# A change to a kernel

A Trainium2 kernel in raw Bass. Each change is traced through the code before it is run; then its result is given, and at the end why.

## The inputs

The reference program's inputs, by name, type and shape:

~~~text
L0_attn_a_inputs_q: float32 [8, 512, 256]
L0_attn_a_Wq: float32 [256, 256]
L0_attn_a_bq: float32 [256]
L0_attn_a_Wk: float32 [256, 256]
L0_attn_a_bk: float32 [256]
L0_attn_a_Wv: float32 [256, 256]
L0_attn_a_bv: float32 [256]
L0_attn_a_Wo: float32 [256, 256]
L0_attn_a_bo: float32 [256]
L0_attn_b_in_proj_w: float32 [1024, 256]
L0_attn_b_conv_w: float32 [512, 512, 4]
L0_attn_b_conv_b: float32 [512]
L0_attn_b_dt_w: float32 [512, 512]
L0_attn_b_dt_b: float32 [512]
L0_attn_b_A_log: float32 [512, 16]
L0_attn_b_D: float32 [512]
L0_attn_b_B_w: float32 [16, 512]
L0_attn_b_C_w: float32 [16, 512]
L0_attn_b_out_w: float32 [256, 512]
L0_ffn_Wr: float32 [256, 8]
L0_ffn_br: float32 [8]
L0_ffn_W1: float32 [8, 256, 512]
L0_ffn_b1: float32 [8, 512]
L0_ffn_W2: float32 [8, 512, 256]
L0_ffn_b2: float32 [8, 256]
~~~

## The kernel

This version passes the check below. Parts that the changes do not touch are left out, as marked.

~~~python
from contextlib import ExitStack
import concourse.bass as bass
from concourse import mybir
P = 128
BATCH, SEQ, D = 8, 512, 256
TOK = BATCH * SEQ
NCH = TOK // P
CPB = SEQ // P
KD = D // P
HEAD = 16
E, HID = 8, 512
KH = HID // P
DI, NS, TAPS = 512, 16, 4
KI = DI // P
TILES = NCH + E - 1
PAD = TAPS - 1
LN_EPS, NORM_EPS = 1e-5, 1e-6
F32 = mybir.dt.float32
F32R = mybir.dt.float32r
I32 = mybir.dt.int32
U32 = mybir.dt.uint32
ALU = mybir.AluOpType
ACT = mybir.ActivationFunctionType
AX = mybir.AxisListType
ds = bass.DynSlice
C_ID, C_TRI, C_ONE, C_BLK = 0, P, 2 * P, 3 * P
C_RST = 4 * P
C_THR = C_RST + E * NCH
C_DESC = C_THR + NCH
C_IOTA = C_DESC + E
C_STK = C_IOTA + 40
C_ALL = C_STK + 32
def build(nc, T):
    with ExitStack() as ctx:
        sems = {}
        def S(name):
            if name not in sems:
                sems[name] = ctx.enter_context(nc.semaphore(name))
            return sems[name]
        def sb(name, shape, dt=F32):
            return ctx.enter_context(nc.sbuf_tensor(name, shape, dt))
# ... lines 42 to 48 left out
        blk = cst[:, C_BLK:C_BLK + P]
        tapw = sb("tapw", [P, TAPS, KD, DI])
        zw = sb("zw", [P, KD, DI])
        dtw = sb("dtw", [P, KI, DI])
# ... lines 53 to 63 left out
        AR = 34100
        arena = sb("arena", [P, AR])
        class Space:
            def __init__(self, at):
                self.at = at
            def take(self, n):
                v = arena[:, self.at:self.at + n]
                self.at += n
                assert self.at <= AR, self.at
                return v
# ... lines 74 to 77 left out
        FEED = fs.at
# ... lines 79 to 118 left out
        m_u, m_dt, m_sz = [[s.take(KI * SEQ).rearrange("p (k t) -> p k t", k=KI) for _ in range(2)]
                           for _ in range(3)]
        m_w = s.take(KI * SEQ).rearrange("p (k t) -> p k t", k=KI)
        m_xn = s.take(CPB * D).rearrange("p (c d) -> p c d", c=CPB)
        m_xt = s.take(KD * (SEQ + PAD)).rearrange("p (k t) -> p k t", k=KD)
# ... lines 124 to 126 left out
        m_y = s.take(KI * SEQ).rearrange("p (k t) -> p k t", k=KI)
        m_bc = [sb(f"m_bc{i}", [4 * NS, SEQ], F32R) for i in range(2)]
        ps = [ctx.enter_context(nc.psum_tensor(f"ps{i}", [P, 512], F32)) for i in range(8)]
        xs = nc.dram_tensor("sorted_rows", (TILES * P, D), F32, kind="Internal").ap()
        ys = [nc.dram_tensor(f"sorted_results{r}", (TILES * P, D), F32, kind="Internal").ap() for r in range(2)]
        block = ctx.enter_context(nc.Block())
        def row(c):
            return ds(c, 1) if not isinstance(c, int) else slice(c, c + 1)
        def load_ffn(eng, r):
            for e in range(E):
                eng.dma_start(w1[:, e], T["W1"][e].rearrange("(k p) h -> p k h", p=P)).then_inc(S(f"ld_ffn{r}"), 16)
                eng.dma_start(w2[:, e], T["W2"][e].rearrange("(k p) d -> p k d", p=P)).then_inc(S(f"ld_ffn{r}"), 16)
            eng.dma_start(b2, T["b2"].partition_broadcast(P)).then_inc(S(f"ld_ffn{r}"), 16)
        LD_FFN = 16 * (2 * E + 1)
        @block.sync
        def _(sp):
            xin = T["x"].rearrange("b (c p) d -> p b c d", p=P)
            sp.dma_start(cst[:, :], T["cst"]).then_inc(S("ld_cst"), 16)
            for b in range(BATCH):
                sp.dma_start(x[:, b * CPB:(b + 1) * CPB, :], xin[:, b]).then_inc(S("ld_x"), 16)
            load_ffn(sp, 0)
            sp.wait_ge(S("a_xupd"), BATCH)
            sp.dma_start(ipw, T["ip_x"].rearrange("(k p) d -> p k d", p=P)).then_inc(S("ld_ipw"), 16)
            for k in range(TAPS):
                if k:
                    sp.wait_ge(S("tap_mm"), KD * k)
                sp.dma_start(cw, T["conv"][k].rearrange("(k p) d -> p k d", p=P)).then_inc(S(f"ld_cw{k}"), 16)
            def tiles_loop(r):
                def at(j):
                    return xs[j * P:(j + 1) * P] if isinstance(j, int) else xs[ds(j * P, P)]
                def to(j):
                    return ys[r][j * P:(j + 1) * P] if isinstance(j, int) else ys[r][ds(j * P, P)]
                def load(j, par):
                    sp.dma_start(t_x[par], at(j)).then_inc(S(f"f{r}_x{par}"), 16)
                def store(j, par, n):
                    sp.wait_ge(S(f"f{r}_y{par}"), n)
                    sp.dma_start(to(j), t_y[par]).then_inc(S(f"f{r}_st{par}"), 16)
                H = TILES // 2
                sp.wait_ge(S(f"f{r}_scat"), 16 * NCH)
                load(0, 0)
                load(1, 1)
                def turn(i, more):
                    sp.wait_ge(S(f"f{r}_tr0"), i + 1)
                    load(2 * i + 2, 0)
                    if more:
                        sp.wait_ge(S(f"f{r}_tr1"), i + 1)
                        load(2 * i + 3, 1)
                    store(2 * i, 0, i + 1)
                    store(2 * i + 1, 1, i + 1)
                turn(0, True)
                with sp.Fori(1, H - 1) as i:
                    turn(i, True)
                turn(H - 1, False)
                store(TILES - 1, 0, H + 1)
            tiles_loop(0)
            sp.wait_ge(S("m_xupd"), 2 * BATCH)
            load_ffn(sp, 1)
            tiles_loop(1)
            out = T["out"].rearrange("b (c p) d -> p b c d", p=P)
            for b in range(BATCH):
                sp.wait_ge(S("f1_xupd"), b + 1)
                sp.dma_start(out[:, b], x[:, b * CPB:(b + 1) * CPB, :]).then_inc(S("out_done"), 16)
            sp.wait_ge(S("out_done"), 16 * BATCH)
        @block.gpsimd
        def _(g):
            g.memset(a_y, 0.0).then_inc(S("zero"), 1)
            g.wait_ge(S("zero"), 1)
            z = a_y.rearrange("p c d -> p (c d)")[:, 0:D]
            g.dma_start(xs.rearrange("(n p) d -> p n d", p=P), z.unsqueeze(1).to_broadcast([P, TILES, D]))\
                .then_inc(S("xs_zeroed"), 16)
            g.memset(a_v[:, :, :, P:P + 1], 1.0).then_inc(S("a_vone"), 1)
            def scatter(r):
                g.wait_ge(S(f"f{r}_pos"), 1)
                if r == 0:
                    g.wait_ge(S("xs_zeroed"), 16)
                for c in range(NCH):
                    g.indirect_dma_start(out=xs, out_offset=bass.IndirectOffsetOnAxis(ap=pos[:, c:c + 1], axis=0),
                                         in_=f_xn[:, c, :], in_offset=None).then_inc(S(f"f{r}_scat"), 16)
            def gather(r):
                g.wait_ge(S(f"f{r}_st0"), 16 * (TILES - TILES // 2))
                g.wait_ge(S(f"f{r}_st1"), 16 * (TILES // 2))
                for c in range(NCH):
                    g.indirect_dma_start(out=f_gather[:, c, :], out_offset=None, in_=ys[r],
                                         in_offset=bass.IndirectOffsetOnAxis(ap=pos[:, c:c + 1], axis=0))\
                        .then_inc(S(f"f{r}_g{c // CPB}"), 16)
            scatter(0)
            gather(0)
            g.wait_ge(S("f0_xupd"), BATCH)
            for a in m_a:
                g.memset(a[:, :, 0:1], 0.0).then_inc(S("m_zero"), 1)
            g.memset(m_xt[:, :, 0:PAD], 0.0).then_inc(S("m_zero"), 1)
            def pairs(b):
                for p in range(NS // 2):
                    n = 2 * p
                    g.wait_ge(S("m_c"), NS * b + n + 2)
                    g.wait_ge(S("m_nsum"), (NS // 2) * b + p)
                    g.tensor_tensor(m_q, m_b[n % 4], m_b[(n + 1) % 4], ALU.add).then_inc(S("m_q"), 1)
            pairs(0)
            with g.Fori(1, BATCH) as b:
                pairs(b)
            scatter(1)
            gather(1)
        @block.scalar
        def _(a):
# ... lines 231 to 244 left out
            def xt_copy(b):
                a.wait_ge(S("a_tr"), b + 1)
                a.wait_ge(S("a_kvp"), CPB * b)
                for k in range(KD):
                    last = a.activation(a_xt[:, k, :], ps[k][:, :], ACT.Copy)
                last.then_inc(S("a_xt"), 1)
            def attention(b, more):
                a.wait_ge(S("a_q"), b + 1)
                a.wait_ge(S("a_qf"), b)
                for k in range(KD):
                    last = a.activation(a_eq[:, k, :], ps[2 + k][:, :], ACT.Exp, bias=bq[:, k:k + 1])
                last.then_inc(S("a_eq"), 1)
                a.wait_ge(S("a_kb"), CPB * b + CPB)
                a.wait_ge(S("a_kf"), b)
                a.activation(a_ek, a_k, ACT.Exp).then_inc(S("a_ek"), 1)
                if more:
                    xt_copy(b + 1)
# ... lines 262 to 267 left out
            def feed(r):
                for b in range(BATCH):
                    a.wait_ge(S(f"f{r}_tr"), b + 1)
                    if b >= 2:
                        a.wait_ge(S(f"f{r}_lgmm"), b - 1)
                    for k in range(KD):
                        last = a.activation(f_xt[b % 2][:, k, :], ps[2 * (b % 2) + k][:, :], ACT.Copy)
                    last.then_inc(S(f"f{r}_xt"), 1)
                a.wait_ge(S(f"f{r}_lg"), 1)
                a.activation(r_ex, r_lg, ACT.Exp).then_inc(S(f"f{r}_ex"), 1)
                if r == 0:
                    for k in range(TAPS):
                        for d in range(KD):
                            n = KD * k + d
                            a.wait_ge(S("tap_mm"), n + 1)
                            a.activation(tapw[:, k, d, :], ps[n % 2][:, :], ACT.Copy).then_inc(S("tapw"), 1)
                    a.wait_ge(S("ld_m"), 16 * 6)
                    a.activation(a_neg[:, :, :], a_neg[:, :, :], ACT.Exp).then_inc(S("m_aexp"), 1)
                    a.wait_ge(S("m_aexp"), 1)
                    a.activation(a_neg[:, :, :], a_neg[:, :, :], ACT.Copy, scale=-1.0).then_inc(S("m_aexp"), 1)
                    a.activation(mvec[:, 1, :], mvec[:, 1, :], ACT.Copy, scale=0.5).then_inc(S("m_aexp"), 1)
                def xt(par, n):
                    a.wait_ge(S(f"f{r}_tr{par}"), n + 1)
                    a.wait_ge(S(f"f{r}_h{par}"), n)
                    a.activation(t_xt[par], ps[par][:, 0:KD * P].rearrange("p (k t) -> p k t", k=KD), ACT.Copy)\
                        .then_inc(S(f"f{r}_xt{par}"), 1)
                def relu(e, par, n):
                    a.wait_ge(S(f"f{r}_ht{par}"), n + 1)
                    a.wait_ge(S(f"f{r}_ymm{par}"), n)
                    for k in range(KH):
                        last = a.activation(t_ht[par][:, k, :], ps[4 + par][:, k * P:(k + 1) * P], ACT.Relu,
                                            bias=b1t[:, row(e), k:k + 1].rearrange("p a b -> p (a b)"))
                    last.then_inc(S(f"f{r}_relu{par}"), 1)
                def expert(j):
                    return a.value_load(tile_e[0:1, ds(j, 1)] if not isinstance(j, int) else tile_e[0:1, j:j + 1],
                                        min_val=0, max_val=E - 1)
                H = TILES // 2
                a.wait_ge(S(f"f{r}_pos"), 1)
                xt(0, 0)
                xt(1, 0)
                def turn(i, more):
                    relu(expert(2 * i), 0, i)
                    xt(0, i + 1)
                    relu(expert(2 * i + 1), 1, i)
                    if more:
                        xt(1, i + 1)
                turn(0, True)
                with a.Fori(1, H - 1) as i:
                    turn(i, True)
                turn(H - 1, False)
                relu(expert(TILES - 1), 0, H)
            feed(0)
            def m_xtcopy(n):
                a.wait_ge(S("m_tr"), n + 1)
                a.wait_ge(S("m_zmm"), KI * n)
                for k in range(KD):
                    last = a.activation(m_xt[:, k, PAD:], ps[k][:, :], ACT.Copy)
                last.then_inc(S("m_xt"), 1)
            def m_uevac(n, par, o):
                a.wait_ge(S("m_umm"), KI * n + o + 1)
                if not (isinstance(n, int) and n < 2):
                    a.wait_ge(S("m_y"), n - 1)
                a.activation(m_u[par][:, o, :], ps[o % 2][:, :], ACT.Identity, bias=mvec[:, 0, o:o + 1])\
                    .then_inc(S("m_u"), 1)
            def m_thevac(n, par, o):
                a.wait_ge(S("m_dmm"), KI * n + o + 1)
                a.activation(m_dt[par][:, o, :], ps[o % 2][:, :], ACT.Tanh, bias=mvec[:, 1, o:o + 1], scale=0.5)\
                    .then_inc(S("m_th"), 1)
            def m_bchi(n, par):
                a.wait_ge(S("m_bcmm"), n + 1)
                a.activation(m_bc[par][0:2 * NS, :], ps[0][0:2 * NS, :], ACT.Copy).then_inc(S("m_bchi"), 1)
            def m_zevac(n, par, o):
                a.wait_ge(S("m_zmm"), KI * n + o + 1)
                a.activation(m_sz[par][:, o, :], ps[(o + 1) % 2][:, :], ACT.Tanh, scale=0.5).then_inc(S("m_zth"), 1)
            def m_pre(n, par, slot, half):
                if slot == 0 and half == 0:
                    m_xtcopy(n)
                if slot == 0 and half == 1:
                    m_uevac(n, par, 0)
                if slot == 1 and half == 1:
                    m_uevac(n, par, 1)
                if slot == 3 and half == 1:
                    m_uevac(n, par, 2)
                if slot == 4 and half == 1:
                    m_uevac(n, par, 3)
                if slot in (5, 6):
                    m_thevac(n, par, 2 * (slot - 5) + half)
                if slot == 7 and half == 1:
                    m_bchi(n, par)
                    for o in range(KI):
                        m_zevac(n, par, o)
            def m_scan(b, par, more):
                for st in range(NS):
                    n = NS * b + st
                    if st == 0:
                        a.wait_ge(S("m_w"), b + 1)
                    if not (isinstance(b, int) and n < 2):
                        a.wait_ge(S("m_scan"), n - 1)
                    for k in range(KI):
                        last = a.activation(m_a[st % 2][:, k, 1:], m_dt[par][:, k, 1:], ACT.Exp,
                                            scale=a_neg[:, k, st:st + 1])
                    last.then_inc(S("m_exp"), 1)
                    a.wait_ge(S("m_db"), n + 1)
                    a.activation(m_b[st % 4], m_b[st % 4], ACT.Copy, bias=1e-6).then_inc(S("m_eps"), 1)
                    if more:
                        m_pre(b + 1, 1 - par, st // 2, st % 2)
            a.wait_ge(S("m_zero"), 3)
            a.wait_ge(S("f0_xupd"), BATCH)
            a.wait_ge(S("m_aexp"), 3)
            for slot in range(8):
                for half in range(2):
                    m_pre(0, 0, slot, half)
            m_scan(0, 0, True)
            with a.Fori(0, (BATCH - 2) // 2) as i:
                m_scan(2 * i + 1, 1, True)
                m_scan(2 * i + 2, 0, True)
            m_scan(BATCH - 1, 1, False)
            feed(1)
        @block.vector
        def _(v):
            chain = S("v_chain")
            count = [0]
            def link(ins):
                count[0] += 1
                ins.then_inc(chain, 1)
                v.wait_ge(chain, count[0])
            def row_stats(c):
                return v.bn_stats(out=stats[:, row(c), :].rearrange("p a s -> p (a s)"),
                                  in_=x[:, row(c), :].rearrange("p a d -> p (a d)"))
            def layer_norm_scales(r):
# ... lines 398 to 401 left out
                link(v.tensor_tensor(t, m2e, m2o, ALU.add))
                v.tensor_scalar(mean[:, :], q, 0.5, None, ALU.mult)
                link(v.tensor_scalar(var, t, 1.0 / D, LN_EPS, ALU.mult, ALU.add))
                link(v.tensor_tensor(q, d, d, ALU.mult))
# ... lines 406 to 412 left out
            def ln_apply(out, c):
                return v.tensor_scalar(out, x[:, row(c), :].rearrange("p a d -> p (a d)"), mean[:, row(c)],
                                       rstd[:, row(c)], ALU.subtract, ALU.mult)
# ... lines 416 to 421 left out
            def a_norm(b):
                v.wait_ge(S("a_tr"), b)
                for c in range(CPB):
                    last = ln_apply(a_xn[:, c, :], CPB * b + c)
                last.then_inc(S("a_xn"), 1)
            def a_project(b, more):
                v.wait_ge(S("a_eq"), b + 1)
                for k in range(KD):
# ... lines 430 to 440 left out
                v.wait_ge(S("a_ek"), b + 1)
                v.tensor_scalar(a_ek, a_ek, 1.0, None, ALU.min).then_inc(S("a_ekmin"), 1)
                v.wait_ge(S("a_ekmin"), b + 1)
                v.scalar_tensor_tensor(out=a_k, in0=a_k, scalar=0.0, in1=a_ek, op0=ALU.max, op1=ALU.add)\
# ... lines 445 to 456 left out
            def a_qfeature(b):
                v.wait_ge(S("a_eq"), b + 1)
                v.wait_ge(S("a_on"), b)
                v.scalar_tensor_tensor(out=a_qf, in0=a_eq, scalar=1.0, in1=a_rq, op0=ALU.min, op1=ALU.add)\
                    .then_inc(S("a_qf"), 1)
            def a_mask(b):
                v.wait_ge(S("a_kvmm"), b + 1)
                for k in range(KD):
                    g = ps[0][:, k * (P + 1):(k + 1) * (P + 1)]
                    v.tensor_tensor(a_kv[:, k, :], g[:, 0:P], blk, ALU.mult)
                    last = v.tensor_scalar(a_z[:, k, :], blk, g[:, P:P + 1], None, ALU.mult)
                last.then_inc(S("a_mask"), 1)
            def a_update(b):
# ... lines 470 to 476 left out
                xv = x[:, ds(CPB * b, CPB) if not isinstance(b, int) else slice(CPB * b, CPB * b + CPB), :]
                v.tensor_tensor(xv, xv, a_y, ALU.add).then_inc(S("a_xadd"), 1)
                v.wait_ge(S("a_xadd"), b + 1)
                for c in range(CPB):
                    last = row_stats(CPB * b + c)
                last.then_inc(S("a_xupd"), 1)
            def attention(b, before, more):
                a_project(b, more)
                if before:
                    a_normalise(b - 1)
                a_qfeature(b)
                a_mask(b)
                if before:
                    a_update(b - 1)
# ... lines 491 to 500 left out
            def feed(r, updated, n_updated):
# ... lines 502 to 547 left out
                link(v.tensor_reduce(r_te40, c2, AX.X, ALU.add))
                v.tensor_scalar(tile_e[:, :], r_te40, float(E - 1), None, ALU.min).then_inc(S(f"f{r}_pos"), 1)
                def hid(par, n):
                    v.wait_ge(S(f"f{r}_h{par}"), n + 1)
                    v.wait_ge(S(f"f{r}_ht{par}"), n)
                    v.tensor_copy(t_h[par], ps[2 + par][:, :]).then_inc(S(f"f{r}_hc{par}"), 1)
                def res(j, par, n):
                    e = v.value_load(tile_e[0:1, ds(j, 1)] if not isinstance(j, int) else tile_e[0:1, j:j + 1],
                                     min_val=0, max_val=E - 1)
                    v.wait_ge(S(f"f{r}_ymm{par}"), n + 1)
                    v.wait_ge(S(f"f{r}_st{par}"), 16 * n)
                    v.tensor_tensor(t_y[par], ps[6 + par][:, 0:D], b2[:, row(e), :].rearrange("p a d -> p (a d)"), ALU.add)\
                        .then_inc(S(f"f{r}_y{par}"), 1)
                H = TILES // 2
# ... lines 562 to 564 left out
                def turn(i):
                    hid(1, i)
                    res(2 * i, 0, i)
                    hid(0, i + 1)
                    res(2 * i + 1, 1, i)
# ... lines 570 to 585 left out
            v.wait_ge(S("m_zero"), 3)
            v.tensor_copy(stack[:, :], cst[0:4 * NS, C_STK:C_STK + 2 * NS]).then_inc(S("m_stack"), 1)
            layer_norm_scales("m")
            def m_norm(n):
                v.wait_ge(S("m_tr"), n)
                for c in range(CPB):
                    last = ln_apply(m_xn[:, c, :], CPB * n + c)
                last.then_inc(S("m_xn"), 1)
            def m_dtw(n, par):
                v.wait_ge(S("m_th"), KI * n + KI)
                v.tensor_scalar(m_dt[par], m_dt[par], 1.0, 0.5, ALU.add, ALU.mult).then_inc(S("m_dt0"), 1)
                v.wait_ge(S("m_dt0"), n + 1)
                v.tensor_scalar(m_dt[par], m_dt[par], 1e-4, 1.0, ALU.max, ALU.min).then_inc(S("m_dt1"), 1)
                v.wait_ge(S("m_dt1"), n + 1)
                v.tensor_tensor(m_w, m_dt[par], m_u[par], ALU.mult).then_inc(S("m_w"), 1)
            def m_bclo(n, par):
                v.wait_ge(S("m_bchi"), n + 1)
                v.tensor_tensor(m_bc[par][2 * NS:4 * NS, :], ps[0][0:2 * NS, :], m_bc[par][0:2 * NS, :].bitcast(F32),
                                ALU.subtract).then_inc(S("m_bclo"), 1)
            def m_gate(n, par, o):
                v.wait_ge(S("m_zth"), KI * n + o + 1)
                v.scalar_tensor_tensor(out=m_sz[par][:, o, :], in0=m_sz[par][:, o, :], scalar=1.0,
                                       in1=ps[(o + 1) % 2][:, :], op0=ALU.add, op1=ALU.mult).then_inc(S("m_sz"), 1)
            def m_final(b, par):
                v.wait_ge(S("m_nsum"), (NS // 2) * (b + 1))
                v.wait_ge(S("m_sz"), KI * (b + 1))
                for k in range(KI):
                    last = v.scalar_tensor_tensor(out=m_y[:, k, :], in0=m_u[par][:, k, :], scalar=mvec[:, 2, k:k + 1],
                                                  in1=ps[4 + k][:, :], op0=ALU.mult, op1=ALU.add)
                last.then_inc(S("m_y0"), 1)
                v.wait_ge(S("m_y0"), b + 1)
                v.scalar_tensor_tensor(out=m_y, in0=m_y, scalar=0.5, in1=m_sz[par], op0=ALU.mult, op1=ALU.mult)\
                    .then_inc(S("m_y"), 1)
            def m_update(b):
                for h in range(2):
                    v.wait_ge(S("m_omm"), 2 * b + h + 1)
                    c = CPB * b + 2 * h
                    xv = x[:, ds(c, 2) if not isinstance(c, int) else slice(c, c + 2), :]
                    v.tensor_tensor(xv, ps[h][:, :].rearrange("p (c d) -> p c d", c=2), xv, ALU.add)\
                        .then_inc(S("m_xupd"), 1)
                v.wait_ge(S("m_xupd"), 2 * b + 2)
                for c in range(CPB):
                    last = row_stats(CPB * b + c)
                last.then_inc(S("m_stat"), 1)
            def m_db(b, par, st):
                n = NS * b + st
                v.wait_ge(S("m_bb"), n + 1)
                if st >= 4:
                    v.wait_ge(S("m_q"), (NS // 2) * b + (st - 4) // 2 + 1)
                elif not (isinstance(b, int) and b == 0):
                    v.wait_ge(S("m_q"), (NS // 2) * b - 2 + st // 2 + 1)
                v.tensor_tensor(m_b[st % 4], m_w, ps[2][:, :].unsqueeze(1).to_broadcast([P, KI, SEQ]), ALU.mult)\
                    .then_inc(S("m_db"), 1)
            def m_scan(b, par, before, more):
                if more:
                    m_norm(b + 1)
                m_db(b, par, 0)
                for st in range(NS):
                    n = NS * b + st
                    v.wait_ge(S("m_exp"), n + 1)
                    v.tensor_scalar(m_a[st % 2][:, :, 1:], m_a[st % 2][:, :, 1:], 0.006737946999085467,
                                    148.4131591025766, ALU.max, ALU.min).then_inc(S("m_clip"), 1)
                    if st + 1 < NS:
                        m_db(b, par, st + 1)
                    v.wait_ge(S("m_clip"), n + 1)
                    v.wait_ge(S("m_eps"), n + 1)
                    bt = m_b[st % 4].rearrange("p k t -> p (k t)")
                    v.tensor_tensor_scan(out=bt, data0=m_a[st % 2].rearrange("p k t -> p (k t)"), data1=bt,
                                         initial=0.0, op0=ALU.mult, op1=ALU.add).then_inc(S("m_scan"), 1)
                    v.wait_ge(S("m_scan"), n + 1)
                    v.wait_ge(S("m_cb"), n + 1)
                    v.tensor_tensor(m_b[st % 4], m_b[st % 4], ps[3][:, :].unsqueeze(1).to_broadcast([P, KI, SEQ]),
                                    ALU.mult).then_inc(S("m_c"), 1)
                    if before and st == 1:
                        m_final(b - 1, 1 - par)
                    if before and st == 5:
                        m_update(b - 1)
                    if more and st == 15:
                        m_dtw(b + 1, 1 - par)
                    if more and st == 15:
                        m_bclo(b + 1, 1 - par)
                        for o in range(KI):
                            m_gate(b + 1, 1 - par, o)
            m_norm(0)
            m_dtw(0, 0)
            m_bclo(0, 0)
            for o in range(KI):
                m_gate(0, 0, o)
            m_scan(0, 0, False, True)
            with v.Fori(0, (BATCH - 2) // 2) as i:
                m_scan(2 * i + 1, 1, True, True)
                m_scan(2 * i + 2, 0, True, True)
            m_scan(BATCH - 1, 1, True, False)
            m_final(BATCH - 1, 1)
            m_update(BATCH - 1)
            feed(1, "m_stat", BATCH)
        @block.tensor
        def _(t):
            def turned(bank, src, k, n):
                return t.transpose(bank, src[:, k * P:(k + 1) * P], ident)
            def a_turn(b):
                t.wait_ge(S("a_xn"), b + 1)
                t.wait_ge(S("a_xt"), b)
                t.wait_ge(S("a_mask"), b)
                for k in range(KD):
                    for c in range(CPB):
                        last = turned(ps[k][:, c * P:(c + 1) * P], a_xn[:, c, :], k, c)
                last.then_inc(S("a_tr"), 1)
            def a_project(b):
                t.wait_ge(S("a_xt"), b + 1)
                if not (isinstance(b, int) and b == 0):
                    t.wait_ge(S("a_qf"), b)
                for m in range(KD):
# ... lines 699 to 708 left out
            def a_attend(b):
                t.wait_ge(S("a_qf"), b + 1)
                t.wait_ge(S("a_mask"), b + 1)
                for k in range(KD):
                    t.matmul(ps[2 + k][:, :], a_kv[:, k, :], a_qf[:, k, :], start=True, stop=True)
                    last = t.matmul(ps[4 + k][:, :], a_z[:, k, :], a_qf[:, k, :], start=True, stop=True)
                last.then_inc(S("a_on"), 1)
            def a_kvmm(b):
                t.wait_ge(S("a_kf"), b + 1)
                for k in range(KD):
                    for c in range(CPB):
                        last = t.matmul(ps[0][:, k * (P + 1):(k + 1) * (P + 1)], a_k[:, c, k * P:(k + 1) * P],
                                        a_v[:, c, k, :], start=(c == 0), stop=(c == CPB - 1))
                last.then_inc(S("a_kvmm"), 1)
            def a_out(b):
                t.wait_ge(S("a_o"), b + 1)
                for c in range(CPB):
                    for k in range(KD):
                        last = t.matmul(ps[6 + c // 2][:, (c % 2) * D:(c % 2) * D + D], a_o[:, k, c * P:(c + 1) * P],
                                        wo[:, k, :], start=(k == 0), stop=(k == KD - 1))
                last.then_inc(S("a_ymm"), 1)
            def attention(b, before, more):
                a_project(b)
                if before:
                    t.wait_ge(S("a_rq"), b + 1)
                    t.wait_ge(S("a_eq"), b + 1)
                    t.wait_ge(S("a_kb"), CPB * b + CPB)
                    a_attend(b - 1)
                a_kvmm(b)
                if before:
                    a_out(b - 1)
                if more:
                    a_turn(b + 1)
# ... lines 742 to 751 left out
            def feed(r):
# ... lines 753 to 771 left out
                if r == 0:
                    t.wait_ge(S("ld_ipw"), 16)
                    for k in range(TAPS):
                        t.wait_ge(S(f"ld_cw{k}"), 16)
                        for d in range(KD):
# ... lines 777 to 782 left out
                            last.then_inc(S("tap_mm"), 1)
                    t.wait_ge(S("tapw"), TAPS * KD)
                def tr(par, n):
                    t.wait_ge(S(f"f{r}_x{par}"), 16 * (n + 1))
                    t.wait_ge(S(f"f{r}_xt{par}"), n)
                    for k in range(KD):
                        last = turned(ps[par][:, k * P:(k + 1) * P], t_x[par], k, 0)
                    last.then_inc(S(f"f{r}_tr{par}"), 1)
                def expert(j):
                    return t.value_load(tile_e[0:1, ds(j, 1)] if not isinstance(j, int) else tile_e[0:1, j:j + 1],
                                        min_val=0, max_val=E - 1)
                def first(j, par, n):
                    e = expert(j)
                    t.wait_ge(S(f"f{r}_xt{par}"), n + 1)
                    t.wait_ge(S(f"f{r}_hc{par}"), n)
                    for k in range(KD):
                        last = t.matmul(ps[2 + par][:, :], t_xt[par][:, k, :],
                                        w1[:, row(e), k, :].rearrange("p a h -> p (a h)"),
                                        start=(k == 0), stop=(k == KD - 1))
                    last.then_inc(S(f"f{r}_h{par}"), 1)
                def turn_hidden(par, n):
                    t.wait_ge(S(f"f{r}_hc{par}"), n + 1)
                    t.wait_ge(S(f"f{r}_relu{par}"), n)
                    for k in range(KH):
                        last = turned(ps[4 + par][:, k * P:(k + 1) * P], t_h[par], k, 0)
                    last.then_inc(S(f"f{r}_ht{par}"), 1)
                def second(j, par, n):
                    e = expert(j)
                    t.wait_ge(S(f"f{r}_relu{par}"), n + 1)
                    t.wait_ge(S(f"f{r}_y{par}"), n)
                    for k in range(KH):
                        last = t.matmul(ps[6 + par][:, 0:D], t_ht[par][:, k, :],
                                        w2[:, row(e), k, :].rearrange("p a h -> p (a h)"),
                                        start=(k == 0), stop=(k == KH - 1))
                    last.then_inc(S(f"f{r}_ymm{par}"), 1)
                H = TILES // 2
# ... lines 819 to 822 left out
                first(0, 0, 0)
                def turn(i, more):
                    turn_hidden(0, i)
                    first(2 * i + 1, 1, i)
                    tr(0, i + 1)
                    second(2 * i, 0, i)
                    turn_hidden(1, i)
                    first(2 * i + 2, 0, i + 1)
                    if more:
                        tr(1, i + 1)
                    second(2 * i + 1, 1, i)
                turn(0, True)
                with t.Fori(1, H - 1) as i:
                    turn(i, True)
                turn(H - 1, False)
                turn_hidden(0, H)
                second(TILES - 1, 0, H)
            def logits(r, b):
                t.wait_ge(S(f"f{r}_xt"), b + 1)
                for c in range(CPB):
                    j = (CPB * b + c) * E
                    for k in range(KD):
                        last = t.matmul(ps[7][:, j:j + E], f_xt[b % 2][:, k, c * P:(c + 1) * P], wr[:, k, :],
                                        start=(k == 0), stop=(k == KD - 1))
                last.then_inc(S(f"f{r}_lgmm"), 1)
            feed(0)
            def m_turn(n):
                t.wait_ge(S("m_xn"), n + 1)
                t.wait_ge(S("m_sz"), KI * n)
                for k in range(KD):
                    for c in range(CPB):
                        last = turned(ps[k][:, c * P:(c + 1) * P], m_xn[:, c, :], k, c)
                last.then_inc(S("m_tr"), 1)
            def m_conv(n, o):
                t.wait_ge(S("m_xt"), n + 1)
                if o == 2:
                    t.wait_ge(S("m_u"), KI * n + 1)
                    if not (isinstance(n, int) and n < 2):
                        t.wait_ge(S("m_xupd"), 2 * (n - 1) - 1)
                if o == 3:
                    t.wait_ge(S("m_u"), KI * n + 2)
                    if not (isinstance(n, int) and n < 2):
                        t.wait_ge(S("m_xupd"), 2 * (n - 1))
                for k in range(TAPS):
                    for d in range(KD):
                        last = t.matmul(ps[o % 2][:, :], tapw[:, k, d, o * P:(o + 1) * P], m_xt[:, d, k:k + SEQ],
                                        start=(k == 0 and d == 0), stop=(k == TAPS - 1 and d == KD - 1))
                last.then_inc(S("m_umm"), 1)
            def m_dtmm(n, o):
                t.wait_ge(S("m_u"), KI * n + KI)
                if o >= 2:
                    t.wait_ge(S("m_th"), KI * n + o - 1)
                for k in range(KI):
                    last = t.matmul(ps[o % 2][:, :], dtw[:, k, o * P:(o + 1) * P], m_u[m_par[0]][:, k, :],
                                    start=(k == 0), stop=(k == KI - 1))
                last.then_inc(S("m_dmm"), 1)
            def m_bcmm(n):
                t.wait_ge(S("m_th"), KI * n + 3)
                for k in range(KI):
                    last = t.matmul(ps[0][0:2 * NS, :], bcw[:, k, :], m_u[m_par[0]][:, k, :],
                                    start=(k == 0), stop=(k == KI - 1))
                last.then_inc(S("m_bcmm"), 1)
            def m_zmm(n, o):
                if o == 0:
                    t.wait_ge(S("m_th"), KI * n + KI)
                if o == 1:
                    t.wait_ge(S("m_bclo"), n + 1)
                if o >= 2:
                    t.wait_ge(S("m_sz"), KI * n + o - 1)
                for k in range(KD):
                    last = t.matmul(ps[(o + 1) % 2][:, :], zw[:, k, o * P:(o + 1) * P], m_xt[:, k, PAD:],
                                    start=(k == 0), stop=(k == KD - 1))
                last.then_inc(S("m_zmm"), 1)
            def m_out(b, n):
                t.wait_ge(S("m_y"), b + 1)
                if n is not None:
                    t.wait_ge(S("m_u"), KI * n + 2)
                else:
                    t.wait_ge(S("m_sz"), KI * BATCH)
                    if b:
                        t.wait_ge(S("m_xupd"), 2 * b)
                for c in range(CPB):
                    for k in range(KI):
                        last = t.matmul(ps[c // 2][:, (c % 2) * D:(c % 2) * D + D], m_y[:, k, c * P:(c + 1) * P],
                                        outw[:, k, :], start=(k == 0), stop=(k == KI - 1))
                    if c % 2:
                        last.then_inc(S("m_omm"), 1)
            m_par = [0]
            def m_pre(n, par, slot, half):
                m_par[0] = par
                if slot == 0 and half == 0:
                    m_turn(n)
                if slot == 0 and half == 1:
                    m_conv(n, 0)
                if slot == 1 and half == 1:
                    m_conv(n, 1)
                if slot == 3 and half == 1:
                    m_conv(n, 2)
                if slot == 4 and half == 1:
                    m_conv(n, 3)
                if slot in (5, 6):
                    m_dtmm(n, 2 * (slot - 5) + half)
                if slot == 7 and half == 1:
                    m_bcmm(n)
                    for o in range(KI):
                        m_zmm(n, o)
            def spread(b, par, st):
                n = NS * b + st
                t.wait_ge(S("m_db"), n)
                t.matmul(ps[2][:, :], stack[:, st:st + 1].to_broadcast([4 * NS, P]), m_bc[par][:, :],
                         start=True, stop=True).then_inc(S("m_bb"), 1)
                t.wait_ge(S("m_c"), n)
                t.matmul(ps[3][:, :], stack[:, NS + st:NS + st + 1].to_broadcast([4 * NS, P]), m_bc[par][:, :],
                         start=True, stop=True).then_inc(S("m_cb"), 1)
            def m_nsum(b, p):
                t.wait_ge(S("m_q"), (NS // 2) * b + p + 1)
                if p == 0:
                    t.wait_ge(S("m_y0"), b)
                for k in range(KI):
                    last = t.matmul(ps[4 + k][:, :], ident, m_q[:, k, :], start=(p == 0), stop=(p == NS // 2 - 1))
                last.then_inc(S("m_nsum"), 1)
            def m_scan(b, par, before, more):
                t.wait_ge(S("m_bclo"), b + 1)
                for slot in range(NS // 2):
                    for half in range(2):
                        spread(b, par, 2 * slot + half)
                        if before and slot == 0 and half == 0:
                            m_nsum(b - 1, NS // 2 - 1)
                        if before and slot == 2 and half == 1:
                            m_out(b - 1, b + 1 if more else None)
                        if more:
                            m_pre(b + 1, 1 - par, slot, half)
                    if slot:
                        m_nsum(b, slot - 1)
            t.wait_ge(S("m_stack"), 1)
            for slot in range(8):
                for half in range(2):
                    m_pre(0, 0, slot, half)
            m_scan(0, 0, False, True)
            with t.Fori(0, (BATCH - 2) // 2) as i:
                m_scan(2 * i + 1, 1, True, True)
                m_scan(2 * i + 2, 0, True, True)
            m_scan(BATCH - 1, 1, True, False)
            m_nsum(BATCH - 1, NS // 2 - 1)
            m_out(BATCH - 1, None)
            feed(1)
def kernel(**inputs):
    import numpy as np
    import concourse.bacc as bacc
    from concourse import mybir as mb
    from concourse.bass_utils import run_bass_kernel_spmd as run
    def a(name):
        return np.asarray(inputs[name])
    def cols(v):
        return v.reshape(-1, P).T
    cst = np.zeros((P, C_ALL), np.float32)
    i = np.arange(P)
    cst[:, C_ID:C_ID + P] = i[:, None] == i
    cst[:, C_TRI:C_TRI + P] = i[:, None] <= i
    cst[:, C_ONE:C_ONE + P] = 1
    cst[:, C_BLK:C_BLK + P] = i[:, None] // HEAD == i // HEAD
    cst[:, C_RST:C_RST + E * NCH] = np.arange(E * NCH) % NCH != 0
    cst[:, C_THR:C_THR + NCH] = np.arange(NCH) * P
    cst[:, C_DESC:C_DESC + E] = E - np.arange(E)
    cst[:, C_IOTA:C_IOTA + 40] = np.arange(40)
    cst[:, C_STK:C_STK + 32] = i[:, None] % 32 == np.arange(32)
    B = "L0_attn_b_"
    arrays = {
        "cst": cst,
        "x": a("L0_attn_a_inputs_q"),
        "Wq": a("L0_attn_a_Wq"), "Wk": a("L0_attn_a_Wk"), "Wv": a("L0_attn_a_Wv"), "Wo": a("L0_attn_a_Wo"),
        "bq": cols(a("L0_attn_a_bq")),
        "bkv": np.concatenate([a("L0_attn_a_bk"), a("L0_attn_a_bv")]),
        "bo": a("L0_attn_a_bo"),
        "Wr": a("L0_ffn_Wr"), "br": a("L0_ffn_br"), "W1": a("L0_ffn_W1"), "W2": a("L0_ffn_W2"),
        "b1": a("L0_ffn_b1").reshape(E, KH, P).transpose(2, 0, 1),
        "b2": a("L0_ffn_b2"),
        "ip_x": a(B + "in_proj_w")[0:DI],
        "zw": a(B + "in_proj_w")[DI:2 * DI].T,
        "conv": a(B + "conv_w").transpose(2, 1, 0),
        "dtw": a(B + "dt_w").T,
        "bcw": np.concatenate([a(B + "B_w"), a(B + "C_w")]).T,
        "outw": a(B + "out_w").T,
        "A_log": a(B + "A_log").reshape(KI, P, NS).transpose(1, 0, 2),
        "mvec": np.stack([cols(a(B + "conv_b")), cols(a(B + "dt_b")), cols(a(B + "D"))], 1),
    }
    nc = bacc.Bacc("TRN2", target_bir_lowering=False, num_devices=1)
    T, feed = {}, {}
    for name, v in arrays.items():
        v = np.ascontiguousarray(v)
        feed[f"in_{name}"] = v
        T[name] = nc.dram_tensor(f"in_{name}", v.shape, mb.dt.from_np(v.dtype), kind="ExternalInput").ap()
    T["out"] = nc.dram_tensor("out_x", (BATCH, SEQ, D), mb.dt.float32, kind="ExternalOutput").ap()
    build(nc, T)
    r = run(nc, [feed], core_ids=[0])
    return r.results[0]["out_x"]
~~~

## The check

Each version is built for the chip and then run in the instruction-level simulator with its race detector on. The run must end, and the outputs must be finite and agree with the reference within bounds. A version can fail by a data race, a semaphore race, a deadlock, NaN or inf, wrong values, a read of memory that it has not written, or a refusal by the build. The simulator fills memory that was never written with NaN and refuses most reads of bytes that still belong to an earlier tile. The race detector takes semaphore waits and drains, with what follows from them, as order. Queue order serves between TensorE's matmuls and transposes, except in the row-tile case below; on another engine it does not order a compute instruction's write after an earlier compute instruction's read, whatever the distance. It also counts as data races, when nothing orders them, two engines on one PSUM bank and 32-partition quadrant, reads included; two matmuls from different row tiles of one tiling mode into one bank and quadrant; and two Pool instructions in which different Q7 cores both read or both write the same 16 partitions, the cores being counted from each operand's start partition. A wait on an engine's compute instruction covers its earlier compute instructions. Most reads of SBUF or PSUM bytes last written under another tensor's name are refused, padding included.

## Change 1, to the kernel above

~~~diff
--- before.py
+++ after.py
@@ -23,6 +23,14 @@
 ACT = mybir.ActivationFunctionType
 AX = mybir.AxisListType
 ds = bass.DynSlice
+CONV_AT = (2, 3, 4, 5, 11, 12, 13, 15)
+OUT_AT = (7, 8)
+DT_AT = (17, 19, 21, 23)
+BC_AT = 24
+Z_AT = (25, 27, 28, 29)
+U_AT = (2, 3, 7, 8)
+TH_AT = (9, 10, 11, 12)
+ZTH_AT = (13, 14, 15, 15)
 C_ID, C_TRI, C_ONE, C_BLK = 0, P, 2 * P, 3 * P
 C_RST = 4 * P
 C_THR = C_RST + E * NCH
@@ -339,23 +347,19 @@
             def m_zevac(n, par, o):
                 a.wait_ge(S("m_zmm"), KI * n + o + 1)
                 a.activation(m_sz[par][:, o, :], ps[(o + 1) % 2][:, :], ACT.Tanh, scale=0.5).then_inc(S("m_zth"), 1)
-            def m_pre(n, par, slot, half):
-                if slot == 0 and half == 0:
+            def m_pre(n, par, st):
+                if st == 0:
                     m_xtcopy(n)
-                if slot == 0 and half == 1:
-                    m_uevac(n, par, 0)
-                if slot == 1 and half == 1:
-                    m_uevac(n, par, 1)
-                if slot == 3 and half == 1:
-                    m_uevac(n, par, 2)
-                if slot == 4 and half == 1:
-                    m_uevac(n, par, 3)
-                if slot in (5, 6):
-                    m_thevac(n, par, 2 * (slot - 5) + half)
-                if slot == 7 and half == 1:
+                if st in U_AT:
+                    m_uevac(n, par, U_AT.index(st))
+                if st in TH_AT:
+                    m_thevac(n, par, TH_AT.index(st))
+                if st == 13:
                     m_bchi(n, par)
+                if st in ZTH_AT:
                     for o in range(KI):
-                        m_zevac(n, par, o)
+                        if ZTH_AT[o] == st:
+                            m_zevac(n, par, o)
             def m_scan(b, par, more):
                 for st in range(NS):
                     n = NS * b + st
@@ -370,13 +374,12 @@
                     a.wait_ge(S("m_db"), n + 1)
                     a.activation(m_b[st % 4], m_b[st % 4], ACT.Copy, bias=1e-6).then_inc(S("m_eps"), 1)
                     if more:
-                        m_pre(b + 1, 1 - par, st // 2, st % 2)
+                        m_pre(b + 1, 1 - par, st)
             a.wait_ge(S("m_zero"), 3)
             a.wait_ge(S("f0_xupd"), BATCH)
             a.wait_ge(S("m_aexp"), 3)
-            for slot in range(8):
-                for half in range(2):
-                    m_pre(0, 0, slot, half)
+            for st in range(NS):
+                m_pre(0, 0, st)
             m_scan(0, 0, True)
             with a.Fori(0, (BATCH - 2) // 2) as i:
                 m_scan(2 * i + 1, 1, True)
@@ -616,13 +619,14 @@
                 v.wait_ge(S("m_y0"), b + 1)
                 v.scalar_tensor_tensor(out=m_y, in0=m_y, scalar=0.5, in1=m_sz[par], op0=ALU.mult, op1=ALU.mult)\
                     .then_inc(S("m_y"), 1)
-            def m_update(b):
-                for h in range(2):
-                    v.wait_ge(S("m_omm"), 2 * b + h + 1)
-                    c = CPB * b + 2 * h
-                    xv = x[:, ds(c, 2) if not isinstance(c, int) else slice(c, c + 2), :]
-                    v.tensor_tensor(xv, ps[h][:, :].rearrange("p (c d) -> p c d", c=2), xv, ALU.add)\
-                        .then_inc(S("m_xupd"), 1)
+            def m_update(b, h):
+                v.wait_ge(S("m_omm"), 2 * b + h + 1)
+                c = CPB * b + 2 * h
+                xv = x[:, ds(c, 2) if not isinstance(c, int) else slice(c, c + 2), :]
+                v.tensor_tensor(xv, ps[h][:, :].rearrange("p (c d) -> p c d", c=2), xv, ALU.add)\
+                    .then_inc(S("m_xupd"), 1)
+                if h == 0:
+                    return
                 v.wait_ge(S("m_xupd"), 2 * b + 2)
                 for c in range(CPB):
                     last = row_stats(CPB * b + c)
@@ -658,26 +662,32 @@
                                     ALU.mult).then_inc(S("m_c"), 1)
                     if before and st == 1:
                         m_final(b - 1, 1 - par)
-                    if before and st == 5:
-                        m_update(b - 1)
-                    if more and st == 15:
+                    if before and st in (4, 5):
+                        m_update(b - 1, st - 4)
+                    if more and st == 13:
+                        m_bclo(b + 1, 1 - par)
+                        m_gate(b + 1, 1 - par, 0)
+                    if more and st == 14:
+                        m_gate(b + 1, 1 - par, 1)
                         m_dtw(b + 1, 1 - par)
                     if more and st == 15:
-                        m_bclo(b + 1, 1 - par)
-                        for o in range(KI):
-                            m_gate(b + 1, 1 - par, o)
+                        m_gate(b + 1, 1 - par, 2)
+                        m_gate(b + 1, 1 - par, 3)
             m_norm(0)
+            m_bclo(0, 0)
+            m_gate(0, 0, 0)
+            m_gate(0, 0, 1)
             m_dtw(0, 0)
-            m_bclo(0, 0)
-            for o in range(KI):
-                m_gate(0, 0, o)
+            m_gate(0, 0, 2)
+            m_gate(0, 0, 3)
             m_scan(0, 0, False, True)
             with v.Fori(0, (BATCH - 2) // 2) as i:
                 m_scan(2 * i + 1, 1, True, True)
                 m_scan(2 * i + 2, 0, True, True)
             m_scan(BATCH - 1, 1, True, False)
             m_final(BATCH - 1, 1)
-            m_update(BATCH - 1)
+            m_update(BATCH - 1, 0)
+            m_update(BATCH - 1, 1)
             feed(1, "m_stat", BATCH)
         @block.tensor
         def _(t):
@@ -853,21 +863,19 @@
                     for c in range(CPB):
                         last = turned(ps[k][:, c * P:(c + 1) * P], m_xn[:, c, :], k, c)
                 last.then_inc(S("m_tr"), 1)
-            def m_conv(n, o):
-                t.wait_ge(S("m_xt"), n + 1)
-                if o == 2:
-                    t.wait_ge(S("m_u"), KI * n + 1)
-                    if not (isinstance(n, int) and n < 2):
-                        t.wait_ge(S("m_xupd"), 2 * (n - 1) - 1)
-                if o == 3:
-                    t.wait_ge(S("m_u"), KI * n + 2)
-                    if not (isinstance(n, int) and n < 2):
-                        t.wait_ge(S("m_xupd"), 2 * (n - 1))
-                for k in range(TAPS):
+            def m_conv(n, o, h):
+                if h == 0:
+                    t.wait_ge(S("m_xt"), n + 1)
+                    if o >= 2:
+                        t.wait_ge(S("m_u"), KI * n + o - 1)
+                        if not (isinstance(n, int) and n < 2):
+                            t.wait_ge(S("m_xupd"), 2 * (n - 1) + o - 3)
+                for k in range(2 * h, 2 * h + 2):
                     for d in range(KD):
                         last = t.matmul(ps[o % 2][:, :], tapw[:, k, d, o * P:(o + 1) * P], m_xt[:, d, k:k + SEQ],
                                         start=(k == 0 and d == 0), stop=(k == TAPS - 1 and d == KD - 1))
-                last.then_inc(S("m_umm"), 1)
+                if h:
+                    last.then_inc(S("m_umm"), 1)
             def m_dtmm(n, o):
                 t.wait_ge(S("m_u"), KI * n + KI)
                 if o >= 2:
@@ -893,45 +901,38 @@
                     last = t.matmul(ps[(o + 1) % 2][:, :], zw[:, k, o * P:(o + 1) * P], m_xt[:, k, PAD:],
                                     start=(k == 0), stop=(k == KD - 1))
                 last.then_inc(S("m_zmm"), 1)
-            def m_out(b, n):
+            def m_out(b, h, more):
                 t.wait_ge(S("m_y"), b + 1)
-                if n is not None:
-                    t.wait_ge(S("m_u"), KI * n + 2)
+                if more:
+                    t.wait_ge(S("m_u"), KI * (b + 2) + h + 1)
+                elif b < BATCH - 1:
+                    t.wait_ge(S("m_sz"), KI * BATCH)
                 else:
-                    t.wait_ge(S("m_sz"), KI * BATCH)
-                    if b:
-                        t.wait_ge(S("m_xupd"), 2 * b)
-                for c in range(CPB):
+                    t.wait_ge(S("m_xupd"), 2 * b)
+                for c in (2 * h, 2 * h + 1):
                     for k in range(KI):
-                        last = t.matmul(ps[c // 2][:, (c % 2) * D:(c % 2) * D + D], m_y[:, k, c * P:(c + 1) * P],
+                        last = t.matmul(ps[h][:, (c % 2) * D:(c % 2) * D + D], m_y[:, k, c * P:(c + 1) * P],
                                         outw[:, k, :], start=(k == 0), stop=(k == KI - 1))
-                    if c % 2:
-                        last.then_inc(S("m_omm"), 1)
+                last.then_inc(S("m_omm"), 1)
+            def m_pre(n, q):
+                if q == 0:
+                    m_turn(n)
+                if q in CONV_AT:
+                    i = CONV_AT.index(q)
+                    m_conv(n, i // 2, i % 2)
+                if q in DT_AT:
+                    m_dtmm(n, DT_AT.index(q))
+                if q == BC_AT:
+                    m_bcmm(n)
+                if q in Z_AT:
+                    m_zmm(n, Z_AT.index(q))
             m_par = [0]
-            def m_pre(n, par, slot, half):
-                m_par[0] = par
-                if slot == 0 and half == 0:
-                    m_turn(n)
-                if slot == 0 and half == 1:
-                    m_conv(n, 0)
-                if slot == 1 and half == 1:
-                    m_conv(n, 1)
-                if slot == 3 and half == 1:
-                    m_conv(n, 2)
-                if slot == 4 and half == 1:
-                    m_conv(n, 3)
-                if slot in (5, 6):
-                    m_dtmm(n, 2 * (slot - 5) + half)
-                if slot == 7 and half == 1:
-                    m_bcmm(n)
-                    for o in range(KI):
-                        m_zmm(n, o)
-            def spread(b, par, st):
-                n = NS * b + st
-                t.wait_ge(S("m_db"), n)
+            def spread_b(b, par, st):
+                t.wait_ge(S("m_db"), NS * b + st)
                 t.matmul(ps[2][:, :], stack[:, st:st + 1].to_broadcast([4 * NS, P]), m_bc[par][:, :],
                          start=True, stop=True).then_inc(S("m_bb"), 1)
-                t.wait_ge(S("m_c"), n)
+            def spread_c(b, par, st):
+                t.wait_ge(S("m_c"), NS * b + st)
                 t.matmul(ps[3][:, :], stack[:, NS + st:NS + st + 1].to_broadcast([4 * NS, P]), m_bc[par][:, :],
                          start=True, stop=True).then_inc(S("m_cb"), 1)
             def m_nsum(b, p):
@@ -943,28 +944,35 @@
                 last.then_inc(S("m_nsum"), 1)
             def m_scan(b, par, before, more):
                 t.wait_ge(S("m_bclo"), b + 1)
-                for slot in range(NS // 2):
-                    for half in range(2):
-                        spread(b, par, 2 * slot + half)
-                        if before and slot == 0 and half == 0:
-                            m_nsum(b - 1, NS // 2 - 1)
-                        if before and slot == 2 and half == 1:
-                            m_out(b - 1, b + 1 if more else None)
-                        if more:
-                            m_pre(b + 1, 1 - par, slot, half)
-                    if slot:
-                        m_nsum(b, slot - 1)
+                spread_b(b, par, 0)
+                spread_c(b, par, 0)
+                spread_b(b, par, 1)
+                m_par[0] = 1 - par
+                for q in range(2 * NS):
+                    st = q // 2
+                    if q % 2 == 0 and 1 <= st < NS - 1:
+                        spread_b(b, par, st + 1)
+                    if q % 2 == 1 and st < NS - 1:
+                        spread_c(b, par, st + 1)
+                    if before and q == 1:
+                        m_nsum(b - 1, NS // 2 - 1)
+                    if before and q in OUT_AT:
+                        m_out(b - 1, OUT_AT.index(q), more)
+                    if more:
+                        m_pre(b + 1, q)
+                    if q % 4 == 2 and q >= 6:
+                        m_nsum(b, (q - 6) // 4)
             t.wait_ge(S("m_stack"), 1)
-            for slot in range(8):
-                for half in range(2):
-                    m_pre(0, 0, slot, half)
+            for q in range(2 * NS):
+                m_pre(0, q)
             m_scan(0, 0, False, True)
             with t.Fori(0, (BATCH - 2) // 2) as i:
                 m_scan(2 * i + 1, 1, True, True)
                 m_scan(2 * i + 2, 0, True, True)
             m_scan(BATCH - 1, 1, True, False)
             m_nsum(BATCH - 1, NS // 2 - 1)
-            m_out(BATCH - 1, None)
+            m_out(BATCH - 1, 0, False)
+            m_out(BATCH - 1, 1, False)
             feed(1)
 def kernel(**inputs):
     import numpy as np
~~~

### Trace

1. The diff, hunk by hunk.
 - New tables CONV_AT, OUT_AT, DT_AT, BC_AT, Z_AT give TensorE half-step indices 0..31. U_AT, TH_AT, ZTH_AT give ScalarE scan steps.
 - Scalar `m_pre` takes `st`: xtcopy 0; u at 2, 3, 7, 8; th at 9..12; bchi 13; zevac at 13, 14, 15, 15.
 - Vector `m_update(b, h)` is split over steps 4 and 5 (ps0, ps1, `m_omm`, `m_xupd`).
 - Vector in the loop: bclo and gate 0 at 13; gate 1 and `m_dtw` at 14; gates 2, 3 at 15. Prologue order: norm, bclo, gates 0, 1, `m_dtw`, gates 2, 3.
 - Tensor: `m_conv` in halves of two taps, `m_out` in halves, `spread` split into b and c (ps2, ps3), and a new q loop with `m_nsum` at q=6, 10, ..., 30.

2. Tensor order for batch b, preparing n=b+1: q0 turn; q2–3 conv 0 into ps0; q4–5 conv 1 into ps1; q7, q8 `m_out` halves; q11–12 conv 2; q13, 15 conv 3; q17, 19, 21, 23 dtmm; q24 bcmm; q25, 27, 28, 29 zmm. Each conv group starts at k=0, d=0 and stops at k=3, d=1. Between its halves only other banks (2–7) are written, so nothing reopens ps0 or ps1. `m_umm` rises once per o. The accumulation holds.

3. Do ps0 and ps1 change hands safely? `m_out(b-1, h, True)` waits `m_u` at `KI * (b + 2) + h + 1` with its own b one lower, so 4n+1 for ps0 and 4n+2 for ps1. Conv 2 waits `2 * (n - 1) + o - 3` = 2(n-1)-1 and conv 3 waits 2(n-1); these equal the old literals, and they are the counts after `m_update(n-2, 0)` and `m_update(n-2, 1)`. For n=1 no `m_out` exists and the integer test skips the wait. dtmm 0 waits for all four u, dtmm 2 and 3 for th 1 and 2, bcmm for th 3, zmm 0 for th 4, zmm 1 for bclo, zmm 2 and 3 for gates 0 and 1. Every reuse of a bank follows its last reader.

4. Can the queues lock at the early steps? Tensor q8 needs `m_u` 4n+2, made by scalar st 3, which needs `m_db(3)`. That needs spread_b(3), at q4, and vector step 2, which needs spread_c(2), at q3. All lie before q8. Vector step 1 runs `m_final(b-1)`, needing `m_nsum(b-1, 7)` at q1. Vector step 4 runs `m_update(b-1, 0)`, needing q7; step 5 needs q8 and spread_c(5) at q9. Scalar st 7 needs conv 2 done at q12, which needs `m_xupd` from vector step 4. No cycle.

5. The late steps: scalar st 9 needs q17, where spread_c(9) needs vector step 8; scalar st 12 needs q23. Tensor q25 waits th 4 from scalar st 12, whose `m_db(12)` uses spread_b(12), at q22. Vector 13 does its scan with spread_c(13) (q25) and spread_b(14) (q26), then bclo frees q27. q28 issues spread_b(15) ahead of zmm 2; vector 14 uses it, and gate 1 frees zmm 3 at q29, after spread_c(15). Gates 2 and 3 take scalar st 15. This drains too.

6. `m_q` pacing: `m_db(14)` waits for pair 5, which waits for `m_nsum` p=4 at q22; spread_b(14) itself comes only at q26. `m_db(6)` needs p=0 at q6. p=6 is at q30, p=7 in the next batch at q1. The last batch ends with `m_nsum(BATCH - 1, NS // 2 - 1)`. The pacing agrees.

7. Last batch: `m_out(6, h, False)` waits `m_sz` 32, all gates; `m_out(7, h, False)` waits `m_xupd` 14, both updates of batch 6. In `m_update`, row statistics run only for h=1, after `m_xupd` 2b+2. `m_par[0] = 1 - par` is set before the q loop, and is 0 in the prologue, as dtmm and bcmm need.

8. Does `m_dtw` at step 14 overwrite `m_w` under `m_db(15)`? That read is issued early in step 14, on the same engine, before the scan. `v.wait_ge(S("m_scan"), n + 1)` then waits on a later Vector instruction and so covers it. The write after read is ordered.

9. Read after write on `m_w` in the loop: `m_dtw(b+1)` ends at step 14 with `v.tensor_tensor(m_w, ...)`. Step 15 issues its scan afterwards and waits on `m_scan`, so the next `m_db(b+1, par, 0)` is behind the finished write.

10. The same question in the prologue. Before the change, the order was `m_dtw(0, 0)`, then `m_bclo(0, 0)`. `m_db(0, 0, 0)` waits `m_bb` 1, whose spread waits `m_bclo` 1; bclo stood after the `m_w` write on Vector, so that wait covered it. Now `m_bclo(0, 0)` comes first, and the wait on it no longer covers `m_w`.

11. Which other wait covers it? After the write Vector runs gate 2 (`m_zth` 3), gate 3 (`m_zth` 4), `m_norm(1)` (`m_tr` 1) and `m_db(0, 0, 0)` (`m_bb` 1). zevac 2 and 3 follow zmm 2 and 3, which wait `m_sz` 1 and 2, gates 0 and 1, both ahead of `m_dtw`. `m_tr` 1 is the first turn, earlier still. On TensorE, spread_b(0, 0, 0) follows zmm 3 and waits `m_bclo` 1 and `m_db` 0. The wait for `m_sz` 4 is in `m_turn(1)` at q0, after that spread. `m_w` 1 is awaited only by ScalarE, in scan step 0, whose exponentials precede no instruction that `m_bb` 1 depends on. Inside `m_dtw` the last wait is `m_dt1` 1, for the instruction before the `m_w` write. Nothing printed orders write and read.

12. Does queue order help? The check takes waits and drains as order, with queue order serving TensorE. The Trainium skill's VectorE page says the per-op DRAIN does not make a same-engine read after write safe; it also records that one intervening op removed the stale values seen. Six instructions stand between here, and the simulated values would likely be right, while the detector still has an unordered pair. The code itself waits for its own far older results, as `m_final` does on `m_sz`.

13. Left out: parts of `layer_norm_scales`, `feed`, `a_project`, `a_normalise` and `a_update`; none lies between the `m_w` write and the first `m_db`. Weighing: banks, counts and progress close; the prologue pair on `m_w` is open on every schedule. The forecast is a data race reported at the first `m_db`, with some doubt over whether the detector lets distance serve a read after a write.

Verdict before the run: it fails with a data race (chance of passing: 17 in 100).

### Result

The version failed with a data race.

~~~text
RaceCondition: Single-core race (core 0)
READ(arena) without proper synchronization with prior op WRITE(arena) which is DVE instruction #566, but this READ is only synchronized with DVE instructions through #565.
Prior Instruction I-2987 : DVE TensorTensor wait:S[m_dt1]>=1 out=[dt.float32@arena_set+12288:[[34100, 128], [1, 2048]]] in=[dt.float32@arena_set+4096:[[34100, 128], [1, 2048]], dt.float32@arena_set:[[34100, 128], [1, 2048]]] op=AluOpType.mult  update:S[m_w]++1
Current Instruction I-2998 : DVE TensorTensor wait:S[m_bb]>=1 out=[dt.float32@arena_set+20486:[[34100, 128], [1, 2048]]] in=[dt.float32@arena_set+12288:[[34100, 128], [1, 2048]], dt.float32@ps2_set:[[512, 128], [0, 4], [1, 512]]] op=AluOpType.mult  update:S[m_db]++1
~~~

## Trying a fix

Step 10 names this fault: I-2987, DVE #566, is the m_w write in m_dtw(0, 0), and I-2998 is m_db(0, 0, 0), synchronized only through #565. The first m_db of a batch has to wait for m_w; loop batches already have the m_scan wait.

~~~diff
--- before.py
+++ after.py
@@ -633,4 +633,6 @@
                 last.then_inc(S("m_stat"), 1)
             def m_db(b, par, st):
+                if st == 0:
+                    v.wait_ge(S("m_w"), b + 1)
                 n = NS * b + st
                 v.wait_ge(S("m_bb"), n + 1)
~~~

Each m_dtw raises m_w once and stands before m_db(b, par, 0) on Vector, so the count b + 1 is reached without any later instruction and orders the read behind the write. The next increment comes from Vector after the wait, so the semaphore is safe. No space is used. The remaining doubt is a second fault in the moved gates, conv halves or bank handovers, which recount cleanly. Chance of passing: 90 in 100.

The patched version passed the check.

The run confirms that waiting for `m_w` closes the race, and no second fault shows; the patched version was not run on a chip. The patch cures the fault: Vector now waits for the finished write before `m_db(b, par, 0)`. It keeps the whole change; in later batches the `m_scan` wait already gives that order. No other printed place needs mending.

## Why change 1 failed

The deciding rule is the check's: waits and drains order a Vector read after a Vector write, and queue distance does not. Before the change the cover was indirect, through TensorE's `t.wait_ge(S("m_bclo"), b + 1)` on an instruction behind the multiply. On a chip probably only the checker objects: the VectorE page measured that one intervening DVE op removes the stale read, and six stand here. That is a measurement, and this kernel on a chip is not run.

The trace in hindsight. The forecast was right, and steps 10 and 11 decided it.

Step 4 overstates one need: "vector step 2, which needs spread_c(2), at q3". `m_db(3)` is issued in step 2 ahead of that step's `m_cb` wait, so through Vector's own waits it needs only spread_c(1), at q1; spread_c(2) comes in only because TensorE's queue holds it ahead of spread_b(3). The absence of a cycle stands, and the patched version ran to its end.

The result settles the doubt in step 13: six intervening instructions do not order a read after a write for the detector. The failing run does not test step 12's guess that the simulated values would be right. The fault does not rest on left-out lines.

To carry over. When instructions of one engine are reordered in a prologue, check each later read on that engine for a wait that still covers its producer, including cover that came indirectly through another engine's wait on an instruction now moved ahead of the producer.
